# Output projection split into three batches of groups, two of them moved into the last attention iterations on PE, ACT and DVE

A Trainium2 kernel in raw Bass, reviewed for correctness before it was run.

## The reference

~~~python
import numpy as np
import jax
import jax.numpy as jnp
def _softmax(x, axis=-1):
    return jax.nn.softmax(x, axis=axis)
def _gelu(x):
    return jax.nn.gelu(x, approximate=True)
def _silu(x):
    return jax.nn.silu(x)
def _sigmoid(x):
    return jax.nn.sigmoid(x)
def _layernorm(x, axis=-1, eps=1e-05):
    m = jnp.mean(x, axis=axis, keepdims=True)
    v = jnp.var(x, axis=axis, keepdims=True)
    return (x - m) / jnp.sqrt(v + eps)
def _scatter_add(tgt, idx, src, axis=0):
    return tgt.at[idx].add(src)
def _segment_sum(src, seg, n):
    return jax.ops.segment_sum(src, seg, n)
kernel_name = 'mk_prb_d1_jaxref_r8_d39e0a'
def setup_inputs(seed: int=0):
    np.random.seed(seed)
    _w = jnp.asarray
    def _L0_attn_setup():
        import jax, jax.numpy as jnp
        import numpy as np
        NUM_BUCKETS = 63
        def _rp_bucket(N):
            rel = jnp.arange(N)[None, :] - jnp.arange(N)[:, None]
            half = NUM_BUCKETS // 2
            return (jnp.clip(rel, -half, half) + half).astype(jnp.int32)
        key = jax.random.key(seed)
        ks = jax.random.split(key, 7)
        B, N, C, H = (4, 128, 128, 16)
        hd = C // H
        g = lambda k, shp, sc: jax.random.normal(k, shp, jnp.float32) * sc
        return {'x': g(ks[0], (B, N, C), 1.0), 'w_qkv': g(ks[1], (3 * C, C), C ** (-0.5)), 'w_proj': g(ks[2], (C, C), C ** (-0.5)), 'b_proj': jnp.zeros((C,), jnp.float32), 'rpe_q_table': g(ks[3], (H, hd, NUM_BUCKETS), 0.02), 'rpe_k_table': g(ks[4], (H, hd, NUM_BUCKETS), 0.02), 'rpe_v_table': g(ks[5], (H, NUM_BUCKETS, hd), 0.02)}
    _L0_attn_in = _L0_attn_setup()
    def _L0_ffn_setup():
        import jax, jax.numpy as jnp
        import numpy as np
        E = 64
        K = 6
        CAP = 64
        ROUTE_SCALE = 1.0
        key = jax.random.key(seed)
        ks = jax.random.split(key, 9)
        B, S, D, I = (2, 128, 128, 88)
        SI = 2 * I
        s = 0.02
        return {'x': jax.random.normal(ks[0], (B, S, D), jnp.float32), 'gate_w': jax.random.normal(ks[1], (E, D), jnp.float32) * s, 'gate_b': jnp.zeros((E,), jnp.float32), 'w1': jax.random.normal(ks[2], (E, I, D), jnp.float32) * s, 'w2': jax.random.normal(ks[3], (E, D, I), jnp.float32) * s, 'w3': jax.random.normal(ks[4], (E, I, D), jnp.float32) * s, 'ws1': jax.random.normal(ks[5], (SI, D), jnp.float32) * s, 'ws2': jax.random.normal(ks[6], (D, SI), jnp.float32) * s, 'ws3': jax.random.normal(ks[7], (SI, D), jnp.float32) * s}
    _L0_ffn_in = _L0_ffn_setup()
    _d = {'L0_attn_x': _L0_attn_in['x'], 'L0_attn_w_qkv': _L0_attn_in['w_qkv'], 'L0_attn_w_proj': _L0_attn_in['w_proj'], 'L0_attn_b_proj': _L0_attn_in['b_proj'], 'L0_attn_rpe_q_table': _L0_attn_in['rpe_q_table'], 'L0_attn_rpe_k_table': _L0_attn_in['rpe_k_table'], 'L0_attn_rpe_v_table': _L0_attn_in['rpe_v_table'], 'L0_ffn_gate_w': _L0_ffn_in['gate_w'], 'L0_ffn_gate_b': _L0_ffn_in['gate_b'], 'L0_ffn_w1': _L0_ffn_in['w1'], 'L0_ffn_w2': _L0_ffn_in['w2'], 'L0_ffn_w3': _L0_ffn_in['w3'], 'L0_ffn_ws1': _L0_ffn_in['ws1'], 'L0_ffn_ws2': _L0_ffn_in['ws2'], 'L0_ffn_ws3': _L0_ffn_in['ws3']}
    _x0 = _d['L0_attn_x']
    _d['L0_attn_x'] = jax.random.normal(jax.random.fold_in(jax.random.key(seed), 1), (4, 1024, 128), dtype=_x0.dtype)
    del _x0
    return _d
def reference(L0_attn_x, L0_attn_w_qkv, L0_attn_w_proj, L0_attn_b_proj, L0_attn_rpe_q_table, L0_attn_rpe_k_table, L0_attn_rpe_v_table, L0_ffn_gate_w, L0_ffn_gate_b, L0_ffn_w1, L0_ffn_w2, L0_ffn_w3, L0_ffn_ws1, L0_ffn_ws2, L0_ffn_ws3):
    def _L0_attn_ref(x, w_qkv, w_proj, b_proj, rpe_q_table, rpe_k_table, rpe_v_table):
        import jax, jax.numpy as jnp
        import numpy as np
        NUM_BUCKETS = 63
        def _rp_bucket(N):
            rel = jnp.arange(N)[None, :] - jnp.arange(N)[:, None]
            half = NUM_BUCKETS // 2
            return (jnp.clip(rel, -half, half) + half).astype(jnp.int32)
        B, N, C = x.shape
        H = rpe_k_table.shape[0]
        hd = C // H
        scale = hd ** (-0.5)
        qkv = (x @ w_qkv.T).reshape(B, N, 3, H, hd).transpose(2, 0, 3, 1, 4)
        q, k, v = (qkv[0] * scale, qkv[1], qkv[2])
        attn = jnp.einsum('bhid,bhjd->bhij', q, k)
        rp = _rp_bucket(N)
        idx = rp[None, None]
        qL = jnp.einsum('bhid,hdm->bhim', q, rpe_k_table)
        attn = attn + jnp.take_along_axis(qL, idx, axis=-1)
        kL = jnp.einsum('bhjd,hdm->bhjm', k * scale, rpe_q_table)
        attn = attn + jnp.swapaxes(jnp.take_along_axis(kL, idx, axis=-1), 2, 3)
        attn = jax.nn.softmax(attn, axis=-1)
        out = jnp.einsum('bhij,bhjd->bhid', attn, v)
        a_t = attn.transpose(2, 3, 0, 1)
        S = jax.vmap(lambda a, seg: jax.ops.segment_sum(a, seg, num_segments=NUM_BUCKETS))(a_t, rp)
        out = out + jnp.einsum('inbh,hnd->bhid', S, rpe_v_table)
        x_out = out.transpose(0, 2, 1, 3).reshape(B, N, C)
        return x_out @ w_proj.T + b_proj
    def _L0_ffn_ref(x, gate_w, gate_b, w1, w2, w3, ws1, ws2, ws3):
        import jax, jax.numpy as jnp
        import numpy as np
        E = 64
        K = 6
        CAP = 64
        ROUTE_SCALE = 1.0
        shape = x.shape
        D = shape[-1]
        xf = x.reshape(-1, D)
        T = xf.shape[0]
        scores = jax.nn.softmax(xf @ gate_w.T, axis=-1)
        _, idx = jax.lax.top_k(scores + gate_b, K)
        weights = jnp.take_along_axis(scores, idx, axis=1) * ROUTE_SCALE
        flat_e = idx.reshape(-1)
        order = jnp.argsort(flat_e)
        se = flat_e[order]
        counts = jnp.bincount(flat_e, length=E)
        starts = jnp.cumsum(counts) - counts
        pos = jnp.arange(T * K) - starts[se]
        tok = order // K
        xb = jnp.zeros((E, CAP, D), xf.dtype).at[se, pos].set(xf[tok], mode='drop')
        h = jax.nn.silu(jnp.einsum('ecd,eid->eci', xb, w1)) * jnp.einsum('ecd,eid->eci', xb, w3)
        yb = jnp.einsum('eci,edi->ecd', h, w2)
        valid = (pos < CAP).astype(xf.dtype)
        contrib = yb[se, jnp.minimum(pos, CAP - 1)]
        wf = weights.reshape(-1)[order] * valid
        y = jnp.zeros_like(xf).at[tok].add(contrib * wf[:, None])
        z = jax.nn.silu(xf @ ws1.T) * (xf @ ws3.T) @ ws2.T
        return (y + z).reshape(shape)
    x = L0_attn_x
    xn = _layernorm(x, axis=-1)
    x = x + _L0_attn_ref(xn, L0_attn_w_qkv, L0_attn_w_proj, L0_attn_b_proj, L0_attn_rpe_q_table, L0_attn_rpe_k_table, L0_attn_rpe_v_table) + _L0_ffn_ref(xn, L0_ffn_gate_w, L0_ffn_gate_b, L0_ffn_w1, L0_ffn_w2, L0_ffn_w3, L0_ffn_ws1, L0_ffn_ws2, L0_ffn_ws3)
    return x
_drawn_inputs = setup_inputs
def setup_inputs(seed=0):
    import zlib
    import numpy as np
    out = dict(_drawn_inputs(seed))
    spreads = {'L0_attn_b_proj': (0.0, 0.367), 'L0_ffn_gate_b': (0.0, 0.8)}
    factors = {'L0_attn_rpe_q_table': 39.96,
     'L0_attn_rpe_k_table': 64.0,
     'L0_attn_rpe_v_table': 16.493,
     'L0_ffn_gate_w': 8.0,
     'L0_ffn_w1': 8.0,
     'L0_ffn_w2': 8.0,
     'L0_ffn_w3': 8.0,
     'L0_ffn_ws1': 8.0,
     'L0_ffn_ws2': 8.0,
     'L0_ffn_ws3': 8.0}
    for name, (base, spread) in spreads.items():
        noise = np.random.default_rng([zlib.crc32(name.encode()), seed]).standard_normal(out[name].shape)
        drawn = base * np.exp(spread * noise) if base else spread * noise
        out[name] = jnp.asarray(drawn.astype(out[name].dtype))
    for name, factor in factors.items():
        out[name] = (out[name] * factor).astype(out[name].dtype)
    return out
~~~

## The kernel before

This version passed the check below.

Parts that the change does not touch are left out, as marked.

~~~python
from contextlib import ExitStack
import concourse.bass as bass
from concourse import mybir
F32 = mybir.dt.float32
BF16 = mybir.dt.bfloat16
I32 = mybir.dt.int32
ALU = mybir.AluOpType
ACT = mybir.ActivationFunctionType
AX = mybir.AxisListType
P = 128
COMBOS = 6
K_PART = [0, 0, 1, 1, 0, 2]
Q_PART = [0, 1, 0, 1, 2, 0]
TILE = 32
WIN = 3 * TILE
DIST = 4 * TILE - 1
ROW_M = 64
ROW_C = 67
ROW_K = 73
ROWS = 76
DROW = 1024 + 128
SLOTS = 16
LAG = 4
BIG = 1.0e30
# ... lines 25 to 40 left out
def program(nc, x, wqkvg, w_proj, b_proj, rk_far, rq_far, rk_dist, rq_dist, rv_rows, rv_far,
            gate_b, w13, w2, ws1, ws3, ws2, ident_c, tri_c, kconst_c, vmask_c, slot_c, out):
    B, N, C = x.shape
    T = B * N
    NB = T // P
    G = T // 512
    H = 16
    HD = C // H
    HEADS = B * H
    NJ = N // P
    E = gate_b.shape[1]
    I = w13.shape[3]
    QUADS = E // 4
    assert (T // 512) % 2 == 0 and QUADS % 2 == 0
    SC = float(HD) ** -0.5
    TOPK, CAP = 6, 64
    HALF_LOOPS = (HEADS - 4) // 8
    LOOPS = (HEADS - 4) // 4
    hm = 2 + 4 * HALF_LOOPS
    ctx = ExitStack()
    with ctx:
        def sb(name, shape, dt=F32):
            return ctx.enter_context(nc.sbuf_tensor(name, shape, dt))
        def sem(name):
            return ctx.enter_context(nc.semaphore(name))
        def dram(name, shape, dt=F32):
            return nc.dram_tensor(name, shape, dt, kind="Internal").ap()
# ... lines 68 to 78 left out
        X = sb("X", [P, NB, C])
        XNA = sb("XNA", [P, NB, C])
        VR = sb("VR", [P, B, H, NJ, HD])
        ON = sb("ON", [P, max(NB, 32), C])
        TV = sb("TV", [P, H, 8, HD])
        PT = sb("PT", [P, TILE + NJ * N + TILE])
# ... lines 85 to 90 left out
        WT = sb("WT", [P, 4, NJ, WIN])
# ... lines 92 to 106 left out
        RV = sb("RV", [P, H, HD])
# ... lines 108 to 141 left out
        CF, QR = dq_e[:, 0:512], dq_e[:, 512:N]
        KR, CR = dp_e[:, 0:512], dp_e[:, 512:N]
        QP = [cut(dq_s, 0, [P, 3, 512], BF16)[0]]
        KP = [cut(dp_s, 0, [P, 3, 512], BF16)[0]]
        CP = [cut(pas, 0, [P, 3, 512], BF16)[0]]
# ... lines 147 to 187 left out
        XB = [exb[:, :, :], pas[:, 4 * C:6 * C].rearrange("p (a c) -> p a c", c=C)]
        XBT = [dp_e[:, 256 * p:256 * p + 256] for p in range(2)]
        EH = [dp_e[0:I, 512 + 256 * p:768 + 256 * p] for p in range(2)]
        EG = [dq_e[0:I, 256 * p:256 * p + 256] for p in range(2)]
        EY = [aj_e[0:CAP, 4 * p:4 * p + 4, :] for p in range(2)]
        PS = ctx.enter_context(nc.psum_tensor("PS", [P, 8, 512], F32))
        MISC = PS[:, 6:8, :].rearrange("p a b -> p (a b)")
# ... lines 195 to 224 left out
        dp_psum, dp_copied, dp_out, dp_in = sem("dp_psum"), sem("dp_copied"), sem("dp_out"), sem("dp_in")
        v_ready, pv_done, o_copied, fin_psum, on_ready = (
            sem("v_ready"), sem("pv_done"), sem("o_copied"), sem("fin_psum"), sem("on_ready"))
        scattered, ew_in, ex_T, ex_Tc, ex_h, ex_silu, ex_g, ex_y, ex_yc, ex_out = (
            sem("scattered"), [sem("ew_in0"), sem("ew_in1")], sem("ex_T"), sem("ex_Tc"), sem("ex_h"),
# ... lines 230 to 232 left out
        rel_done, rv_ready, ajk_psum, ajk_copied = sem("rel_done"), sem("rv_ready"), sem("ajk_psum"), sem("ajk_copied")
        gathered, y_added = sem("gathered"), sem("y_added")
        pj_T, pj_Tc, pj_y, pj_add, stored = (
            sem("pj_T"), sem("pj_Tc"), sem("pj_y"), sem("pj_add"), sem("stored"))
        def live(h, c):
            return c is None or 0 <= h < HEADS
        def iterations(eng, body):
            for h in range(-3, 2):
# ... lines 241 to 245 left out
            with eng.Fori(HALF_LOOPS, LOOPS) as i:
                for r in range(4):
                    body(i, 2 + r, False)
            for h in range(HEADS - 2, HEADS + 2):
                body(0, h, True)
        def turns(eng, count, body):
            for g in range(2):
                body(g, g % 2, 0)
            with eng.Fori(1, count // 2 - 1) as k:
                for p in range(2):
                    body(2 * k + p, p, k)
            for g in range(count - 2, count):
                body(g, g % 2, g // 2)
        def after(g, count, n=1):
            return not isinstance(g, int) or g + n < count
        def load_rows(eng, e, p, done=None):
            eng.dma_start(XB[p], xb_d[bass.ds(e * 4 * CAP, 4 * CAP), :].rearrange("(a p) c -> p a c", p=P)).then_inc(done or xb_in[p], 16)
        def load_w13(eng, e, p, done=None):
            eng.dma_start(W13[p].rearrange("p m w i -> p (m w i)"),
                          w13[:, bass.ds(e * 4, 4), :, :].rearrange("p m w i -> p (m w i)")).then_inc(done or ew_in[p], 16)
        def load_w2(eng, e, p, done=None):
            eng.dma_start(W2[p][0:I, :, :], w2[:, bass.ds(e * 4, 4), :]).then_inc(done or w2_in[p], 16)
        def batch_of(h):
            b = h // H
            return b if isinstance(h, int) else nc.s_assert_within(
                b, 0, B - 1, skip_runtime_bounds_check_because="the loops' heads are below HEADS")
        def rows(t, offset, pattern):
            return bass.AP(t.tensor, offset, pattern)
        STORES = 16 * (3 + 3 + 4)
        ZEROS = 16 * (5 + E * CAP // 1024 + 3 * (T // 1024))
        block = ctx.enter_context(nc.Block())
        @block.sync
        def _(sp):
# ... lines 279 to 286 left out
            for g in range(4):
                n = NB // 4
                sp.dma_start(X[:, n * g:n * g + n, :], xv[:, n * g:n * g + n, :]).then_inc(x_in, 16)
            for dst, src in ((tres[:, 0, :], rk_dist), (tres[:, 1, :], rq_dist), (ident[:, :], ident_c)):
                sp.dma_start(dst, src).then_inc(tabs_in, 16)
            for dst, src in ((wq_s, wqkvg), (ws1_s, ws1), (ws3_s, ws3), (wp[:, :], w_proj),
                             (cqk[:, 0, :], rk_far), (cqk[:, 1, :], rq_far)):
                sp.dma_start(dst, src).then_inc(w_in, 16)
# ... lines 295 to 355 left out
            def window_out(c, i, part):
                h = 4 * i + c
                sp.wait_ge(s2_read, SLOTS * h + 8 * part + 8)
                wait(sp, pa_in, 16 * h)
                for s in range(4):
# ... lines 361 to 363 left out
                    sp.dma_start(shear(s, 4 * part, 4 * part + 4, pa_d), src).then_inc(pa_out[part], 16)
            def iteration(i, c, peeled):
                h = 4 * i + c
                on = lambda n: (not peeled) or 0 <= c + n < HEADS
                if on(-1):
                    window_out(c - 1, i, 1)
                if on(3):
                    wait(sp, s2_ready, SLOTS * h)
                    load_stacks(i, c + 3)
                if on(-1):
# ... lines 374 to 382 left out
                if on(2):
                    sp.wait_ge(aj_out, 16 * (h + 3))
                    wait(sp, s2_ready, SLOTS * (h - 1))
                    for s in range(4):
                        sp.dma_start(WT[TILE * s:TILE * s + TILE, (c + 2) % 4, :, :],
# ... lines 388 to 428 left out
            for _ in steps:
                pass
            sp.wait_ge(stack_in[0], 96 * (HEADS // 4 + 1))
            sp.wait_ge(dq_in, 16 * (HEADS + 1))
            sp.wait_ge(xb_in[0], 16 * (QUADS // 2))
            ov = out.rearrange("b (j p) c -> p (b j) c", p=P)
            for g in range(G):
                sp.wait_ge(pj_add, g + 1)
                sp.dma_start(ov[:, g * 4:g * 4 + 4, :], X[:, g * 4:g * 4 + 4, :]).then_inc(stored, 16)
            sp.wait_ge(stored, 16 * G)
        @block.gpsimd
        def _(pool):
# ... lines 441 to 456 left out
            def group(g, p, k2):
                pool.wait_ge(xn_ready, g + 1)
                pool.tensor_copy(XNA[:, bass.ds(g * 4, 4), :], XN).then_inc(xna_copied, 1)
                for m, (F, R, Pt, rdy, done, np_) in enumerate(
# ... lines 461 to 467 left out
                    gstep(pool.tensor_tensor(R[0:np_, :], R[0:np_, :], Pt[0:np_, 1, :], ALU.subtract), 3)
                    pool.tensor_tensor(Pt[0:np_, 2, :], R[0:np_, :], zero_row[0:np_, :], ALU.add).then_inc(done, 1)
            turns(pool, G, group)
            pool.wait_ge(idx_ready, 1)
# ... lines 472 to 483 left out
            for p in range(2):
                pool.wait_ge(ex_out[p], 16 * (QUADS // 2))
            pool.memset(yg[:, :, :], 0.0).then_inc(y_added, 1)
            for blk in range(NB):
                def ystep(m, *a):
                    pool.tensor_tensor(*a).then_inc(y_added, 1)
                    pool.wait_ge(y_added, 5 * blk + m + 1)
                pool.wait_ge(y_added, 5 * blk + 1)
                for k in range(TOPK):
                    pool.indirect_dma_start(
# ... lines 494 to 504 left out
        def _(pe):
            def mm(o, l, r, start=True, stop=True):
                return pe.matmul(o, l, r, start=start, stop=stop, skip_group_check=True)
            pe.sem_inc(fin_psum, 1)
# ... lines 509 to 522 left out
            def group(g, p, k2):
                XTp = XT[:, p, :]
                pe.wait_ge(xt_ready, g + 1)
                wait(pe, cf_ready, g)
                mm(PS[:, 1, :], wq_s[:, 0:C], XTp).then_inc(qk_psum, 1)
                wait(pe, vg_copied, g)
                for q in range(4):
# ... lines 530 to 532 left out
                if not isinstance(g, int) or g > 0:
                    shared_out(g - 1)
                mm(PS[:, 2, :], wq_s[:, C:2 * C], XTp).then_inc(qk_psum, 1)
                mm(PS[0:I, 5, :], ws1_s[:, 0:I], XTp)
                mm(PS[0:I, 6, :], ws3_s[:, 0:I], XTp).then_inc(sh_psum, 1)
                mm(PS[0:I, 7, :], ws1_s[:, I:2 * I], XTp)
                pe.wait_ge(kf_ready, g + 1)
                mm(PS[0:I, 2, :], ws3_s[:, I:2 * I], XTp).then_inc(sh_psum, 1)
                if after(g, G):
                    transposes(g + 1)
                pe.wait_ge(qf_ready, g + 1)
                mm(PS[0:32, 1, :], cqk[:, 0, :], QF)
                mm(PS[32:64, 1, :], cqk[:, 1, :], KF).then_inc(c_psum, 1)
            transposes(0)
            pe.wait_ge(w_in, 16 * 13)
# ... lines 548 to 604 left out
            def unit(i, c, u, which):
                h, r = 4 * i + c, c % 4
                ready, read, bank = ((s1_ready, s1_read, 0), (s2_ready, s2_read, 2))[which]
                if which == 0 and u == 0:
                    pe.wait_ge(stack_in[r], 96 * (i + c // 4 + 1))
                    pe.wait_ge(wt_in[r], 64 * (i + c // 4 + 1))
                if which == 1 and u == 0:
                    pe.wait_ge(mrow_ready, h + 1)
                wait(pe, read, SLOTS * h + u - 1)
                J, half = u // 2, u % 2
                scores(bank + u % 2, half, J, r).then_inc(ready, 1)
            def values(i, c, J):
                h, p = 4 * i + c, c % 2
                pe.wait_ge(s2_read, SLOTS * h + 2 * J + 2)
                if J == 0:
                    pe.wait_ge(v_ready, h + 1)
# ... lines 621 to 628 left out
                        mine.append((q, v, t, e))
                        t = e
                    own.append(mine)
                for n in range(max(map(len, own))):
                    for mine in own:
                        if n < len(mine):
                            q, v, t, e = mine[n]
                            ins = mm(PS[TILE * q:TILE * q + 9, 4 + p, TILE * (t - 8 * q):TILE * (e - 8 * q)],
                                     Vst[:, p, J, v, :], PT[:, TILE + N * J + TILE * t:TILE + N * J + TILE * e],
                                     start=J == 0 and n == 0, stop=J == NJ - 1)
                ins.then_inc(pv_done, 1)
            def misc_free(h, *which):
                for s, v, *per in which:
                    most = HEADS + (s is dq_copied)
                    wait(pe, s, (per[0] if per else 1) * (v if not isinstance(v, int) else min(v, most)))
            def iteration(i, c, peeled):
                h = 4 * i + c
                on = lambda n: (not peeled) or 0 <= c + n < HEADS
                for s in range(SLOTS):
                    if s == 3 and on(0):
                        pe.wait_ge(mparts_ready, h + 1)
                        for I_ in range(NJ):
                            ins = mm(MISC[0:3, I_ * P:(I_ + 1) * P], mparts[:, I_, :], identb[:, :], start=I_ % 4 == 0)
                        ins.then_inc(mrow_psum, 1)
                    if on(1):
                        unit(i, c + 1, s, 0)
                    if s == 0 and on(0):
                        pe.wait_ge(s1_read, SLOTS * h + SLOTS)
                        misc_free(h, (dp_copied, h - 1), (dq_copied, h + 3))
                        for I_ in range(NJ):
                            ins = pe.transpose(MISC[:, I_ * P:(I_ + 1) * P], accm[:, c % 2, I_ * P:(I_ + 1) * P], ident[:, :])
                        ins.then_inc(accT_psum, 1)
                    if s == 14 and on(3):
                        r = (c + 3) % 4
                        pe.wait_ge(stack_in[r], 96 * (i + (c + 3) // 4 + 1))
                        misc_free(h, (mrow_ready, h + 1), (on_ready, h - 1), (aj_copied, h + 3, 2), (dp_copied, h))
                        for a in range(2):
                            ins = mm(MISC[:, 512 * a:512 * a + 512], tab[:, r, 0, :], Qs[:, r, 512 * a:512 * a + 512])
                        ins.then_inc(dq_psum, 1)
                    if s >= LAG and on(0):
                        unit(i, c, s - LAG, 1)
                    if s < LAG and on(-1):
                        unit(i, c - 1, s + SLOTS - LAG, 1)
                    if s == 3 and on(-2):
                        pe.wait_ge(dp_in, 16 * (h - 1))
                        pe.wait_ge(rv_ready, h - 1)
                        for q in range(4):
                            ins = mm(PS[TILE * q:TILE * q + HD, 4 + c % 2, 0:256], RVc[0:DIST, c % 2, :],
                                     dp_s[0:DIST, 256 * q:256 * q + 256], start=False)
                        ins.then_inc(rel_done, 1)
                    if s == 9 and on(-2):
                        misc_free(h, (aj_copied, h + 3, 2), (mrow_ready, h + 1))
                        pe.wait_ge(o_copied, h - 1)
                        for a in range(2):
                            ins = pe.transpose(MISC[:, a * P:a * P + P], Oev[:, c % 2, a * P:a * P + P], ident[:, :])
                        ins.then_inc(fin_psum, 1)
                    if s in (5, 7) and on(2):
# ... lines 686 to 691 left out
                        for a in range(4):
                            J = 4 * part + a
# ... lines 694 to 696 left out
                        for a in range(4):
                            J = 4 * part + a
# ... lines 699 to 713 left out
            pe.wait_ge(dq_copied, hm + 3)
            pe.wait_ge(s1_read, SLOTS * (hm + 1))
            pe.wait_ge(s2_read, SLOTS * hm - LAG)
            def columns_of_four(e, p, k):
                wait(pe, xb_in[p], 16 * (k + p))
                wait(pe, ex_Tc, e - 1)
                for a in range(2):
                    ins = pe.transpose(PS[:, p, a * P:(a + 1) * P], XB[p][:, a, :], ident[:, :])
                ins.then_inc(ex_T, 1)
            def hidden(e, p, k):
# ... lines 724 to 726 left out
                for m in range(4):
                    for w in range(2):
                        ins = mm(PS[0:I, 2 + p, (4 * w + m) * CAP:(4 * w + m + 1) * CAP], W13[p][:, m, w, :],
                                 XBT[p][:, m * CAP:(m + 1) * CAP], start=m == 0 and w == 0)
                ins.then_inc(ex_h, 1)
            def four(e, p, k):
# ... lines 733 to 736 left out
                pe.wait_ge(ex_g, e + 1)
                wait(pe, w2_in[p], 16 * (k + p))
                wait(pe, ex_yc, e - 1)
                for m in range(4):
                    ins = mm(PS[0:CAP, 6 + p, m * C:(m + 1) * C], EG[p][:, m * CAP:(m + 1) * CAP],
                             W2[p][0:I, m, :], start=m == 0)
                ins.then_inc(ex_y, 1)
            pe.wait_ge(turn0_in, 48)
            columns_of_four(0, 0, 0)
            hidden(0, 0, 0)
            columns_of_four(1, 1, 0)
            turns(pe, QUADS, four)
            pe.wait_ge(ex_yc, QUADS)
            for _ in steps:
                pass
            def columns_of(g):
                wait(pe, pj_Tc, g - 1)
                for q in range(4):
                    ins = pe.transpose(PS[:, g % 2, q * P:(q + 1) * P], ON[:, 4 * g + q, :], ident[:, :])
                ins.then_inc(pj_T, 1)
            pe.wait_ge(on_ready, HEADS)
            columns_of(0)
            for g in range(G):
                if g + 1 < G:
                    columns_of(g + 1)
                pe.wait_ge(pj_Tc, g + 1)
                wait(pe, pj_add, g - 1)
                for q in range(4):
                    ins = mm(PS[:, 2 + g % 2, q * P:(q + 1) * P], accm[:, g % 2, q * P:(q + 1) * P], wp[:, :], start=q == 0)
                ins.then_inc(pj_y, 1)
        @block.scalar
        def _(act):
            act.wait_ge(stats_ready, 1)
            act.activation(rstd, rstd, ACT.Sqrt).then_inc(rstd_ready, 1)
            def columns(g, p):
                act.wait_ge(xt_psum, g + 1)
                wait(act, sh_psum, 2 * g - 2)
                act.activation(XT[:, p, :], PS[:, 0, :], ACT.Copy).then_inc(xt_ready, 1)
            def group(g, p, k2):
                act.wait_ge(qk_psum, 2 * g + 1)
                wait(act, stacks_out[p], STORES * k2)
                wait(act, q_cut, g)
                wait(act, c_psum, g)
                act.activation(QF, PS[:, 1, :], ACT.Copy, scale=SC)
                act.activation(QP[p][:, 0, :], PS[:, 1, :], ACT.Copy, scale=SC).then_inc(qf_ready, 1)
                act.wait_ge(qk_psum, 2 * g + 2)
                wait(act, k_cut, g)
                act.activation(KF, PS[:, 2, :], ACT.Copy)
                act.activation(KP[p][:, 0, :], PS[:, 2, :], ACT.Copy).then_inc(kf_ready, 1)
                wait(act, sh_ready, 2 * g)
                for a in range(2):
# ... lines 788 to 792 left out
                wait(act, c_cut, g)
                act.activation(CF[0:64, :], PS[0:64, 1, :], ACT.Copy)
                act.activation(CP[p][0:64, 0, :], PS[0:64, 1, :], ACT.Copy).then_inc(cf_ready, 1)
            columns(0, 0)
            turns(act, G, group)
            act.wait_ge(route_max, 1)
            act.activation(RB[:, :, :].rearrange("p a e -> p (a e)"), RB[:, :, :].rearrange("p a e -> p (a e)"),
                           ACT.Exp).then_inc(route_exp, 1)
            def exps(i, c, u):
                h = 4 * i + c
                act.wait_ge(s2_ready, SLOTS * h + u + 1)
                J, half = u // 2, u % 2
                if isinstance(h, int) and h == 0 and u == 0:
                    act.wait_ge(wts_ready, 1)
                if half == 0:
                    wait(act, pv_done, NJ * (h - 1) + J + 1)
                    wait(act, pa_out[J // 4], 64 * h)
                act.activation(PT[:, TILE + N * J + 512 * half:TILE + N * J + 512 * half + 512],
                               PS[:, 2 + u % 2, :], ACT.Exp).then_inc(s2_read, 1)
            def iteration(i, c, peeled):
                h = 4 * i + c
                on = lambda n: (not peeled) or 0 <= c + n < HEADS
                for s in range(SLOTS):
                    if s < 2 and on(1):
                        act.wait_ge(s1_ready, SLOTS * (h + 1) + s + 1)
                        if s == 0:
                            wait(act, s1_read, SLOTS * (h + 1))
                            wait(act, accT_psum, h)
                        act.activation(accm[:, (c + 1) % 2, 512 * s:512 * s + 512], PS[:, s, :], ACT.Copy).then_inc(s1_read, 1)
                    if s == 3 and on(0):
                        act.wait_ge(mrow_psum, h + 1)
                        act.wait_ge(s1_ready, SLOTS * h + SLOTS)
                        act.activation(Qs[ROW_M:ROW_M + 3, c % 4, :], MISC[0:3, :], ACT.Copy).then_inc(mrow_ready, 1)
                    if s == 14 and on(3):
                        act.wait_ge(dq_psum, h + 4)
                        wait(act, dq_out, 16 * (h + 3))
                        act.activation(dq_e[:, :], MISC, ACT.Copy).then_inc(dq_copied, 1)
                    if s in (5, 7) and on(2):
                        part = (s - 5) // 2
                        act.wait_ge(ajk_psum, 2 * h + 5 + part)
                        wait(act, aj_out, 16 * (h + 2))
                        act.activation(aj_e[:, 4 * part:4 * part + 4, 0:DIST],
                                       PS[:, 7, :].rearrange("p (a n) -> p a n", n=P)[:, :, 0:DIST],
                                       ACT.Copy).then_inc(ajk_copied, 1)
                    if s >= LAG and on(0):
                        exps(i, c, s - LAG)
                    if s < LAG and on(-1):
                        exps(i, c - 1, s + SLOTS - LAG)
                    if s == 4 and on(-2):
                        act.wait_ge(rel_done, h - 1)
                        act.wait_ge(fin_psum, h - 1)
                        act.activation(Oev[:, c % 2, :], PS[:, 4 + c % 2, 0:256], ACT.Copy).then_inc(o_copied, 1)
            steps = iterations(act, iteration)
            next(steps)
            act.wait_ge(dp_out, 16 * (hm - 1))
            act.wait_ge(dq_out, 16 * (hm + 3))
            def copy_columns(e, p):
                act.wait_ge(ex_T, e + 1)
                wait(act, ex_h, e - 1)
                act.activation(XBT[p], PS[:, p, 0:256], ACT.Copy).then_inc(ex_Tc, 1)
            def silu(e, p):
                act.wait_ge(ex_h, e + 1)
                wait(act, ex_g, e - 1)
                act.activation(EH[p], PS[0:I, 2 + p, 0:256], ACT.Silu).then_inc(ex_silu, 1)
            def four(e, p, k):
                if after(e, QUADS):
                    silu(e + 1, 1 - p)
                if after(e, QUADS, 2):
                    copy_columns(e + 2, p)
                act.wait_ge(ex_y, e + 1)
                wait(act, ex_out[p], 16 * k)
                act.activation(EY[p], PS[0:CAP, 6 + p, :].rearrange("p (m c) -> p m c", c=C), ACT.Copy).then_inc(ex_yc, 1)
            act.wait_ge(aj_out, 16 * (hm + 2))
            copy_columns(0, 0)
            silu(0, 0)
            copy_columns(1, 1)
            turns(act, QUADS, four)
            for p in range(2):
                act.wait_ge(ex_out[p], 16 * (QUADS // 2))
            for _ in steps:
                pass
            for g in range(G):
                act.wait_ge(pj_T, g + 1)
                wait(act, pj_y, g - 1)
                act.activation(accm[:, g % 2, 0:512], PS[:, g % 2, :], ACT.Copy).then_inc(pj_Tc, 1)
        @block.vector
        def _(dve):
            n = [0]
            def step(ins):
                n[0] += 1
                ins.then_inc(dve_step, 1)
                dve.wait_ge(dve_step, n[0])
            dve.wait_ge(x_in, 64)
            for k in range(NB):
                ins = dve.bn_stats(st6[:, k, :], X[:, k, :])
            ins.then_inc(bn_done, 1)
            dve.wait_ge(bn_done, 1)
            step(dve.tensor_copy(tmpn[:, 0, :], st6[:, :, 1]))
            step(dve.tensor_tensor(mean, tmpn[:, 0, :], st6[:, :, 4], ALU.add))
            step(dve.tensor_tensor(tmpn[:, 0, :], tmpn[:, 0, :], st6[:, :, 4], ALU.subtract))
            step(dve.tensor_tensor(tmpn[:, 1, :], tmpn[:, 0, :], tmpn[:, 0, :], ALU.mult))
            step(dve.tensor_tensor(rstd, st6[:, :, 2], st6[:, :, 5], ALU.add))
            step(dve.tensor_scalar(rstd, rstd, 1.0 / C, None, ALU.mult))
            step(dve.scalar_tensor_tensor(out=rstd, in0=tmpn[:, 1, :], scalar=0.25, in1=rstd, op0=ALU.mult, op1=ALU.add))
            step(dve.tensor_scalar(mean, mean, 0.5, None, ALU.mult))
            step(dve.tensor_scalar(rstd, rstd, 1e-5, None, ALU.add))
            dve.sem_inc(stats_ready, 1)
            dve.wait_ge(rstd_ready, 1)
# ... lines 901 to 909 left out
            def shared_add(g):
                dve.wait_ge(z_psum, g + 1)
                dve.tensor_tensor(X[:, bass.ds(g * 4, 4), :], X[:, bass.ds(g * 4, 4), :],
                                  PS[:, 0, :].rearrange("p (q c) -> p q c", q=4), ALU.add).then_inc(z_added, 1)
            PER = 3
            def group(g, p, k2):
# ... lines 916 to 942 left out
                for a in range(2):
                    dve.wait_ge(sh_silu, 2 * g + a + 1)
                    dve.tensor_tensor(HG[0:I, a, :], PS[0:I, 6 if a == 0 else 2, :], EX[0:I, a, :], ALU.mult).then_inc(sh_ready, 1)
                assert k[0] == PER
            rows_of(0)
# ... lines 948 to 955 left out
            dve.tensor_copy(identb[:, :], ident[:, :])
            dve.tensor_scalar(cqk[:, 1, :], cqk[:, 1, :], SC, None, ALU.mult).then_inc(cqk_scaled, 1)
            dve.wait_ge(tv_psum, 1)
            for a in range(2):
# ... lines 960 to 979 left out
            dve.memset(RV66[:, :, E:E + 2], BIG)
            step(dve.tensor_tensor(RV66[:, :, 0:E], LG, gb_s[:, :].unsqueeze(1).broadcast_to([P, NB, E]), ALU.add))
            for blk in range(NB):
                ins = dve.max(top8[:, blk, :], RV66[:, blk, :])
# ... lines 984 to 986 left out
            step(ins)
            step(dve.tensor_scalar(maskb, RV66[:, :, 0:E], -BIG, None, ALU.is_equal))
            dve.wait_ge(xna_copied, G)
            step(dve.memset(prevb[:, 0, :], 0.0))
            for blk in range(1, NB):
                ins = dve.tensor_tensor(prevb[:, blk, :], prevb[:, blk - 1, :], maskb[:, blk - 1, :], ALU.add)
                step(ins)
            dve.sem_inc(mask_ready, 1)
            dve.wait_ge(one_set, 1)
            for m in range(NB // 8):
# ... lines 997 to 999 left out
                step(dve.scalar_tensor_tensor(out=RD[:, b8, :], in0=pos, scalar=float(CAP), in1=maskb[:, b8, :],
                                              op0=ALU.is_lt, op1=ALU.mult))
                step(dve.tensor_tensor(RC[:, b8, :], pos, slot_s[:, :].unsqueeze(1).broadcast_to([P, 8, E]), ALU.add))
                step(dve.tensor_tensor(RC[:, b8, :], RC[:, b8, :], RD[:, b8, :], ALU.mult))
            dve.sem_inc(pos_read, 1)
            for blk in range(NB):
                ins = dve.max(top8[:, blk, :], RC[:, blk, :])
            step(ins)
            step(dve.tensor_scalar(RV66[:, :, 0:8], top8, 0.5, 2.0 * E * CAP, ALU.is_lt, ALU.mult))
            step(dve.tensor_tensor(RV66[:, :, 0:8], RV66[:, :, 0:8], top8, ALU.add))
            step(dve.tensor_scalar(RV66[:, :, 0:8], RV66[:, :, 0:8], -1.0, None, ALU.add))
            dve.tensor_copy(idx[:, :, :], RV66[:, :, 0:8]).then_inc(idx_ready, 1)
            dve.memset(PS[:, 4, 0:256], 0.0)
            step(dve.memset(PS[:, 5, 0:256], 0.0))
            dve.memset(aj_e[:, :, DIST:P], 0.0)
            def weights(k):
                step(dve.tensor_tensor(RB, RC, top8[:, :, k:k + 1].broadcast_to([P, NB, E]), ALU.is_equal))
                step(dve.tensor_tensor(RB, RB, RD, ALU.mult))
                step(dve.tensor_reduce(wts[:, k, :], RB, AX.X, ALU.add))
            dve.sem_inc(psum_zeroed, 1)
            def iteration(i, c, peeled):
                h = 4 * i + c
                on = lambda m: (not peeled) or 0 <= c + m < HEADS
                if peeled and c == -3:
                    step(dve.tensor_tensor(RD, RD, LG, ALU.mult))
                for s in range(SLOTS):
                    if on(1) and s >= 2:
                        dve.wait_ge(s1_ready, SLOTS * (h + 1) + s + 1)
                        dst = accm[:, (c + 1) % 2, 512 * (s % 2):512 * (s % 2) + 512]
                        dve.wait_ge(s1_read, SLOTS * (h + 1) + max(2, s - 1))
                        dve.tensor_tensor(dst, PS[:, s % 2, :], dst, ALU.max).then_inc(s1_read, 1)
                    if s == 0 and on(0):
                        dve.wait_ge(accT_psum, h + 1)
                        def hstep(ins, m):
                            ins.then_inc(max_step, 1)
                            dve.wait_ge(max_step, 6 * h + m)
                        hstep(dve.tensor_reduce(mx[:, 0, :], MISC.rearrange("p (a b) -> p a b", a=NJ), AX.X, ALU.max), 1)
                        wait(dve, mrow_psum, h)
                        hstep(dve.tensor_scalar(mx[:, 1, :], mx[:, 0, :], -1.0, None, ALU.mult), 2)
                        hstep(dve.tensor_copy(mparts[:, :, 0], mx[:, 1, :]), 3)
                        hstep(dve.tensor_tensor(mx[:, 2, :], mx[:, 1, :], mparts[:, :, 0], ALU.subtract), 4)
                        hstep(dve.tensor_copy(mparts[:, :, 1], mx[:, 2, :]), 5)
                        hstep(dve.tensor_tensor(mx[:, 3, :], mx[:, 2, :], mparts[:, :, 1], ALU.subtract), 6)
                        dve.tensor_copy(mparts[:, :, 2], mx[:, 3, :]).then_inc(mparts_ready, 1)
                    if s == 4 and on(0):
# ... lines 1045 to 1047 left out
                        dve.tensor_tensor(Vst[:, c % 2, :, :, 0:HD], v.unsqueeze(2).broadcast_to([P, NJ, 8, HD]),
                                          t.unsqueeze(1).broadcast_to([P, NJ, 8, HD]), ALU.add).then_inc(v_ready, 1)
                        wait(dve, rel_done, h - 1)
                        dve.tensor_copy(RVc[0:DIST, c % 2, :],
                                        RV[0:DIST, bass.ds(h % H, 1), :].rearrange("p a d -> p (a d)")).then_inc(rv_ready, 1)
                    if s == 9 and on(-2):
# ... lines 1054 to 1057 left out
                        dve.wait_ge(rden_ready, h - 1)
                        dst = ON[:, 0:NB, :].rearrange("p (b j) (h d) -> p b h j d", b=B, h=H)[
                            :, bass.ds(batch_of(hh), 1), bass.ds(hh % H, 1), :, :].rearrange("p b h (q a) d -> p (b h q) a d", a=2)
                        dve.tensor_tensor(dst, o[:, :, :, 0:HD], rden[:, :, :].unsqueeze(3).broadcast_to([P, 4, 2, HD]),
                                          ALU.mult).then_inc(on_ready, 1)
                    if s in (5, 7) and on(2):
                        part = (s - 5) // 2
# ... lines 1065 to 1067 left out
                        q6 = PS[:, 6, :].rearrange("p (a n) -> p a n", n=P)[:, :, 0:DIST]
                        dve.tensor_tensor(w, q6, w, ALU.add).then_inc(aj_copied, 1)
                    if s == 12 and on(-1):
                        dve.wait_ge(dp_psum, h)
                        wait(dve, dp_out, 16 * (h - 1))
                        dve.tensor_copy(dp_e[:, :], MISC).then_inc(dp_copied, 1)
                if peeled and c < 0:
                    for k in range(2 * c + 6, 2 * c + 8):
                        weights(k)
                if peeled and c == -1:
                    dve.memset(PT[:, 0:TILE], 0.0)
                    dve.memset(PT[:, TILE + NJ * N:], 0.0).then_inc(wts_ready, 1)
            steps = iterations(dve, iteration)
            next(steps)
            dve.wait_ge(dq_out, 16 * (hm + 3))
            def silu(e, p, k):
                dve.wait_ge(ex_silu, e + 1)
                wait(dve, ex_y, e - 1)
                dve.tensor_tensor(EG[p], PS[0:I, 2 + p, 256:512], EH[p], ALU.mult).then_inc(ex_g, 1)
            turns(dve, QUADS, silu)
            for _ in steps:
                pass
            dve.wait_ge(y_added, 5 * NB + 1)
            for g in range(G):
                dve.wait_ge(pj_y, g + 1)
                dve.tensor_tensor(X[:, g * 4:g * 4 + 4, :], X[:, g * 4:g * 4 + 4, :],
                                  PS[:, 2 + g % 2, :].rearrange("p (a c) -> p a c", a=4), ALU.add).then_inc(pj_add, 1)
def kernel(**inputs):
    import numpy as np
    import concourse.bacc as bacc
    from concourse.bass_utils import run_bass_kernel_spmd
    a = {k.replace("L0_", ""): np.asarray(v) for k, v in inputs.items()}
    H, HD, NBK = a["attn_rpe_q_table"].shape
    C = H * HD
    E, D = a["ffn_gate_w"].shape
    I = a["ffn_w1"].shape[1]
    f32 = np.float32
    def by_distance(table, sign):
        return table[..., np.clip(sign * (np.arange(P) - (DIST // 2)), -31, 31) + 31]
    def rows_by_distance(table, sign):
        return by_distance(table, sign).reshape(C, P)
    def far(table, lower, upper):
        t = np.zeros((H, HD, 2, H), f32)
        for h in range(H):
            t[h, :, 0, h] = table[h, :, lower]
            t[h, :, 1, h] = table[h, :, upper]
        return t.reshape(C, 2 * H)
    wqkv = a["attn_w_qkv"]
    vmask = np.zeros((2, 8, P), f32)
    for v in range(8):
        for s in range(4):
            k = value_kind(v, s)
            if k is not None:
                vmask[k, v, TILE * s:TILE * s + TILE] = 1
    kc = np.zeros((9, 2, 1024), f32)
# ... lines 1123 to 1151 left out
    for name, v in arrays.items():
        v = np.ascontiguousarray(v)
        feed[f"in_{name}"] = v
        args.append(nc.dram_tensor(f"in_{name}", v.shape, mybir.dt.from_np(v.dtype), kind="ExternalInput").ap())
    out = nc.dram_tensor("out_0", a["attn_x"].shape, F32, kind="ExternalOutput").ap()
# ... lines 1157 to 1160 left out
~~~

## The change

The output projection used to run entirely after the last attention head. The change lets the groups whose heads are already complete start earlier. A shared helper, `projected(h, s)`, assigns groups to two points in the drained tail of the head pipeline, where the engines have little work, and leaves the rest for after the tail. PE, ACT and DVE each get a `project` function that runs the transpose, copy, matmul and residual-add chain for its share, with the same semaphores counting on across the three calls.

~~~diff
--- before.py
+++ after.py
@@ -257,8 +257,12 @@
             for g in range(count - 2, count):
                 body(g, g % 2, g // 2)
         def after(g, count, n=1):
             return not isinstance(g, int) or g + n < count
+        def projected(h, s):
+            early = G * (HEADS - H) // HEADS
+            return {(HEADS, 10): range(0, early // 2), (HEADS + 1, 0): range(early // 2, early),
+                    (None, None): range(early, G)}.get((h, s), ())
         def load_rows(eng, e, p, done=None):
             eng.dma_start(XB[p], xb_d[bass.ds(e * 4 * CAP, 4 * CAP), :].rearrange("(a p) c -> p a c", p=P)).then_inc(done or xb_in[p], 16)
         def load_w13(eng, e, p, done=None):
             eng.dma_start(W13[p].rearrange("p m w i -> p (m w i)"),
@@ -640,12 +644,31 @@
             def misc_free(h, *which):
                 for s, v, *per in which:
                     most = HEADS + (s is dq_copied)
                     wait(pe, s, (per[0] if per else 1) * (v if not isinstance(v, int) else min(v, most)))
+            def project(groups, heads):
+                def columns_of(g):
+                    wait(pe, pj_Tc, g - 1)
+                    for q in range(4):
+                        ins = pe.transpose(PS[:, g % 2, q * P:(q + 1) * P], ON[:, 4 * g + q, :], ident[:, :])
+                    ins.then_inc(pj_T, 1)
+                pe.wait_ge(on_ready, heads)
+                pe.wait_ge(s2_read, SLOTS * HEADS)
+                columns_of(groups[0])
+                for g in groups:
+                    if g + 1 in groups:
+                        columns_of(g + 1)
+                    pe.wait_ge(pj_Tc, g + 1)
+                    wait(pe, pj_add, g - 1)
+                    for q in range(4):
+                        ins = mm(PS[:, 2 + g % 2, q * P:(q + 1) * P], accm[:, g % 2, q * P:(q + 1) * P], wp[:, :], start=q == 0)
+                    ins.then_inc(pj_y, 1)
             def iteration(i, c, peeled):
                 h = 4 * i + c
                 on = lambda n: (not peeled) or 0 <= c + n < HEADS
                 for s in range(SLOTS):
+                    if projected(h if peeled else -1, s):
+                        project(projected(h, s), HEADS - H)
                     if s == 3 and on(0):
                         pe.wait_ge(mparts_ready, h + 1)
                         for I_ in range(NJ):
                             ins = mm(MISC[0:3, I_ * P:(I_ + 1) * P], mparts[:, I_, :], identb[:, :], start=I_ % 4 == 0)
@@ -748,23 +771,9 @@
             turns(pe, QUADS, four)
             pe.wait_ge(ex_yc, QUADS)
             for _ in steps:
                 pass
-            def columns_of(g):
-                wait(pe, pj_Tc, g - 1)
-                for q in range(4):
-                    ins = pe.transpose(PS[:, g % 2, q * P:(q + 1) * P], ON[:, 4 * g + q, :], ident[:, :])
-                ins.then_inc(pj_T, 1)
-            pe.wait_ge(on_ready, HEADS)
-            columns_of(0)
-            for g in range(G):
-                if g + 1 < G:
-                    columns_of(g + 1)
-                pe.wait_ge(pj_Tc, g + 1)
-                wait(pe, pj_add, g - 1)
-                for q in range(4):
-                    ins = mm(PS[:, 2 + g % 2, q * P:(q + 1) * P], accm[:, g % 2, q * P:(q + 1) * P], wp[:, :], start=q == 0)
-                ins.then_inc(pj_y, 1)
+            project(projected(None, None), HEADS)
         @block.scalar
         def _(act):
             act.wait_ge(stats_ready, 1)
             act.activation(rstd, rstd, ACT.Sqrt).then_inc(rstd_ready, 1)
@@ -808,12 +817,19 @@
                     wait(act, pv_done, NJ * (h - 1) + J + 1)
                     wait(act, pa_out[J // 4], 64 * h)
                 act.activation(PT[:, TILE + N * J + 512 * half:TILE + N * J + 512 * half + 512],
                                PS[:, 2 + u % 2, :], ACT.Exp).then_inc(s2_read, 1)
+            def project(groups):
+                for g in groups:
+                    act.wait_ge(pj_T, g + 1)
+                    wait(act, pj_y, g - 1)
+                    act.activation(accm[:, g % 2, 0:512], PS[:, g % 2, :], ACT.Copy).then_inc(pj_Tc, 1)
             def iteration(i, c, peeled):
                 h = 4 * i + c
                 on = lambda n: (not peeled) or 0 <= c + n < HEADS
                 for s in range(SLOTS):
+                    if projected(h if peeled else -1, s):
+                        project(projected(h, s))
                     if s < 2 and on(1):
                         act.wait_ge(s1_ready, SLOTS * (h + 1) + s + 1)
                         if s == 0:
                             wait(act, s1_read, SLOTS * (h + 1))
@@ -870,12 +886,9 @@
             for p in range(2):
                 act.wait_ge(ex_out[p], 16 * (QUADS // 2))
             for _ in steps:
                 pass
-            for g in range(G):
-                act.wait_ge(pj_T, g + 1)
-                wait(act, pj_y, g - 1)
-                act.activation(accm[:, g % 2, 0:512], PS[:, g % 2, :], ACT.Copy).then_inc(pj_Tc, 1)
+            project(projected(None, None))
         @block.vector
         def _(dve):
             n = [0]
             def step(ins):
@@ -1011,8 +1024,14 @@
             dve.tensor_copy(idx[:, :, :], RV66[:, :, 0:8]).then_inc(idx_ready, 1)
             dve.memset(PS[:, 4, 0:256], 0.0)
             step(dve.memset(PS[:, 5, 0:256], 0.0))
             dve.memset(aj_e[:, :, DIST:P], 0.0)
+            def project(groups):
+                dve.wait_ge(y_added, 5 * NB + 1)
+                for g in groups:
+                    dve.wait_ge(pj_y, g + 1)
+                    dve.tensor_tensor(X[:, g * 4:g * 4 + 4, :], X[:, g * 4:g * 4 + 4, :],
+                                      PS[:, 2 + g % 2, :].rearrange("p (a c) -> p a c", a=4), ALU.add).then_inc(pj_add, 1)
             def weights(k):
                 step(dve.tensor_tensor(RB, RC, top8[:, :, k:k + 1].broadcast_to([P, NB, E]), ALU.is_equal))
                 step(dve.tensor_tensor(RB, RB, RD, ALU.mult))
                 step(dve.tensor_reduce(wts[:, k, :], RB, AX.X, ALU.add))
@@ -1022,8 +1041,10 @@
                 on = lambda m: (not peeled) or 0 <= c + m < HEADS
                 if peeled and c == -3:
                     step(dve.tensor_tensor(RD, RD, LG, ALU.mult))
                 for s in range(SLOTS):
+                    if projected(h if peeled else -1, s):
+                        project(projected(h, s))
                     if on(1) and s >= 2:
                         dve.wait_ge(s1_ready, SLOTS * (h + 1) + s + 1)
                         dst = accm[:, (c + 1) % 2, 512 * (s % 2):512 * (s % 2) + 512]
                         dve.wait_ge(s1_read, SLOTS * (h + 1) + max(2, s - 1))
@@ -1086,13 +1107,9 @@
                 dve.tensor_tensor(EG[p], PS[0:I, 2 + p, 256:512], EH[p], ALU.mult).then_inc(ex_g, 1)
             turns(dve, QUADS, silu)
             for _ in steps:
                 pass
-            dve.wait_ge(y_added, 5 * NB + 1)
-            for g in range(G):
-                dve.wait_ge(pj_y, g + 1)
-                dve.tensor_tensor(X[:, g * 4:g * 4 + 4, :], X[:, g * 4:g * 4 + 4, :],
-                                  PS[:, 2 + g % 2, :].rearrange("p (a c) -> p a c", a=4), ALU.add).then_inc(pj_add, 1)
+            project(projected(None, None))
 def kernel(**inputs):
     import numpy as np
     import concourse.bacc as bacc
     from concourse.bass_utils import run_bass_kernel_spmd
~~~

## The check

The check is the build for the chip, then a run in the instruction-level simulator with its race detector on. The run must end, and the outputs must be finite and agree with the reference within bounds. The ways it can end:

A. it passes
B. a data race: two accesses to the same memory (SBUF, PSUM or DRAM) that nothing orders, a PSUM bank conflict among them
C. a semaphore race: a wait that different increments can meet, or an increment or clear that is not ordered with a wait and can change what the wait sees
D. deadlock or hang: instructions wait on each other for ever, whether the build finds the cycle, the simulator stops, or the run times out
E. NaN or inf turns up in an output or on the way
F. wrong values: finite, but they differ from the reference by more than the check allows
G. a read of memory that was never written or still holds another tile's data, or an access out of bounds
H. the build refuses the kernel: no space, an operand or instruction that the hardware rules do not allow, or a check of the builder such as low-precision accumulation
I. the chip stops the program with an error

## The review, before the run

**Schedule, in numbers.** T = 4096, so G = 8, HEADS = 64, H = 16 and `early` = 8·48//64 = 6. The calls are groups 0–2 at (64, 10), 3–5 at (65, 0) and 6–7 at the end. The tail runs `body(0, h, True)`, so `h` is the integer 62 to 65 there. Loop bodies pass -1 and get `()`. All three engines use the same keys, so each group is issued once per engine and in ascending order.

**ON, the main hazard.** DVE writes batch `hh // H` into rows 8b to 8b+7 and increments `on_ready` once per head. Groups 0–5 read rows 0–23, which are batches 0–2 and so heads 0–47. `pe.wait_ge(on_ready, heads)` with 48 covers exactly these. DVE still writes heads 62 and 63 during iterations 64 and 65, but only to rows 24–31, which do not overlap. Groups 6 and 7 wait for 64.

**Banks 0 and 1.** The s1 scores of head 63 are issued in iteration 62. PE waits `s1_read` ≥ 16·63+16 = 1024 at (63, 0), before its transposes in program order. Nothing uses s1 afterwards, since `on(1)` is false from iteration 63.

**Banks 2 and 3.** The s2 units 12–15 of head 63 run on PE at (64, 0..3). ACT reads them in its own steps 0–3. The new `pe.wait_ge(s2_read, SLOTS * HEADS)` closes the reuse. ACT reaches 1024 before its own `project` at step 10.

**Banks 4 to 7.** `project` does not touch them. Clearing with `start=q == 0` affects banks 2 and 3 only, so the open value sums in 4 and 5 keep their bits.

**accm.** The last attention read is the accT transpose at (63, 0). ACT overwrites it after `pj_T`, which PE increments later. The chain accT_psum → DVE → mparts_ready → PE → mrow_psum → ACT also orders it.

**Counts across the call boundaries.**
- `columns_of(3)` waits `pj_Tc` ≥ 2, so bank 1 of group 1 has been read.
- ACT's group 3 waits `pj_y` ≥ 2, so accm[1] is free.
- The group 3 matmul waits `pj_add` ≥ 2, so bank 3 is free.
- At the last call, `columns_of(6)` waits `pj_Tc` ≥ 5.

The one-ahead transpose stops at the end of each range and restarts with `columns_of(groups[0])`. No group is skipped or done twice.

**X.** DVE waits `y_added` ≥ 5·32+1 = 161 in every call, so Pool's adds come first. SP stores a group after `pj_add` ≥ g+1, unchanged.

**Deadlock, the place that deserves the least trust.** DVE now blocks on `y_added` at (64, 10), before head 63's `dp_copied` and `on_ready`. In the shown code Pool waits for `ex_out`, which belongs to the expert phase between the two head loops, and then for its own steps. It therefore does not need the tail. Lines 494–504 are not visible, but they only have room for the gather and the five steps.

PE's `project` at step 10 needs ACT and DVE to arrive at theirs:
- ACT needs rel_done ≥ 63 and fin_psum ≥ 63 at step 4. PE issued both by step 3.
- The exps of head 63 need `pv_done` up to 504. These are head 62's values, which precede PE's step 3 relative term.
- DVE's step 9 needs the fin transposes that PE issues at step 9, ahead of `project`.

DVE's step 12 copy waits `dp_psum` ≥ 64. The visible `misc_free` at step 14 requires `dp_copied` ≥ h, so PE produces that product within iteration 64 and does not wait on DVE's later steps. At (65, 0) all three engines enter together. Head 63's relative term and Oev copy follow in the same order on each.

**Aliasing.** The left-out allocations could hide an overlap. accm, ON and PS are all in use in steady attention while Pool gathers, so `yg` cannot share them without the earlier version failing too.

**Build and numerics.** Shapes, dtypes and operations are the old ones, and the sum order is unchanged. Ranges are truthy when nonempty, and `groups[0]` and `in` work on them.

Chances: A 93%, B 2.5%, C 0.5%, D 2%, E 0.3%, F 0.7%, G 0.4%, H 0.5%, I 0.1%.

Forecast: A

## The result

The version passed the check.

## Why

The run passed, so what needs explaining is what orders the moved work.

**Which groups move.** The code takes `G` as T // 512. The input is 4 × 1024 rows, so G = 8, HEADS = 64 and H = 16. `early` is 8·48//64 = 6. Groups 0–2 fall at (64, 10), groups 3–5 at (65, 0), and 6–7 come last. Only peeled iterations pass `h`; loop bodies pass -1 and get `()`.

**ON.** Groups 0–5 read rows 0–23, which are batches 0–2 and so heads 0–47. `pe.wait_ge(on_ready, heads)` with `HEADS - H` = 48 covers them. In iterations 64 and 65 DVE still writes heads 62 and 63, in rows 24–31. Had `early` come out as 7, group 6 would have read rows 24–27 behind a wait for 48 heads only. Not run.

**Banks 0 and 1, and accm.** The scores of head 63 are the last s1 scores. PE waits `s1_read` for 16·63 + 16 = 1024 at (63, 0), then transposes accm. The projection transposes follow in PE order, and ACT overwrites accm only after `pj_T`.

**Banks 2 and 3.** Units 12–15 of head 63 are issued on PE in steps 0–3 of iteration 64. `pe.wait_ge(s2_read, SLOTS * HEADS)` asks for 1024, which ACT reaches in its own step 3. The projection matmul also waits for `pj_Tc`, which ACT raises at step 10 or later, behind those reads in its queue. So this hazard is ordered at least twice.

The placement matters here. `project` runs at the start of its step. At (64, 0) PE would have waited for 1024 before issuing the units that let ACT reach it, a deadlock. Not run.

**Counts across the calls.** The semaphores run on without a reset. Each call issues its first transpose with `columns_of(groups[0])` and looks ahead only inside its range, so no group is done twice or skipped. For group 3 the waits that guard reuse are `pj_Tc` ≥ 2, `pj_y` ≥ 2 and `pj_add` ≥ 2, all met by group 1. A call that looked ahead by `g + 1 < G` would have transposed group 3 twice and put `pj_T` one ahead. Not run.

**Open sums.** `start=q == 0` clears bits in bank 2 or 3. The value sums use banks 4 and 5, so their bits stay.

**X.** Every DVE call begins with `dve.wait_ge(y_added, 5 * NB + 1)`, which is 161, the full count of Pool's steps. Pool's adds stand in left-out lines; if they go into X, as the name `y_added` suggests, then without this wait in the early calls DVE and Pool could update the same X rows unordered. Not run.

**Progress.** At (64, 10) ACT has passed the exps and the Oev copy, and DVE has passed step 9, for which PE issues the transposes at its own step 9. DVE's copy at step 12 comes after `project` in DVE order. No wait in `project` asks for `dp_copied`.

**What stays open.** The place where PE issues head 62's values and head 63's distance product is in left-out lines, as are parts of Pool's gather. The finished run shows that these do not block. The code shown does not prove it. No run shows whether the change saves time.

## On a chip

No run on a chip is shown. The page "PSUM — Partial Sum Buffer" of the Trainium skill says that two engines on one bank and quadrant at once raise an error, and that one group clearing another's bits raises none; in the code shown the moved work keeps to banks 0–3 behind semaphore waits, which answers both by design. The gain in time and the real overlap with Pool's gather are left open, and nothing shown bears on them.

## The review in hindsight

The forecast was right. The deciding steps were mapping groups 0–5 to heads 0–47 against a wait for 48, and checking the counts at the seams between calls for groups 3 and 6. It also placed all three engines at step 10 and checked what each had passed by then, which is the right test for moved blocking waits.

One argument was looser than it reads. For the distance product it says the "misc_free at step 14 requires dp_copied ≥ h, so PE produces that product within iteration 64". That wait stands under `on(3)`, which is false at h = 64, so it does not execute there. It shows the order in steady iterations, and it carries over to 64 if the product keeps its place in the tail.

The review credits only the new `s2_read` wait for banks 2 and 3, although `pj_Tc` orders the matmul behind ACT's reads as well. That does not change the verdict.

## What to carry to other kernels

When a closing phase is moved into a pipeline's tail, list per engine what stands before the new call in program order, and check that no wait before it or in it needs, directly or through another engine, work the same engine issues later. Split the waited count by the data that each early piece really reads, and recount every semaphore at the seams between the calls. Keep in each early call the guards that once stood in front of the whole phase, whole or with such a split count.
